# A change to a kernel

A Trainium2 kernel in raw Bass. Each change is traced through the code before it is run; then its result is given, and at the end why.

## The inputs

The reference program's inputs, by name, type and shape:

~~~text
x: float32 [1250, 1024]
src: int32 [40000]
dst: int32 [40000]
L0_gnn_rms_w: float32 [1024]
L0_gnn_W_down: float32 [1024, 256]
L0_gnn_Wl: float32 [256, 256]
L0_gnn_Wr: float32 [256, 256]
L0_gnn_att: float32 [4, 64]
L0_gnn_W_up: float32 [256, 1024]
L0_mix_Wq: float32 [1024, 1024]
L0_mix_bq: float32 [1024]
L0_mix_Wk: float32 [1024, 1024]
L0_mix_bk: float32 [1024]
L0_mix_Wv: float32 [1024, 1024]
L0_mix_bv: float32 [1024]
L0_mix_Wo: float32 [1024, 1024]
L0_mix_bo: float32 [1024]
L0_ffn_gate_w: float32 [512, 1024]
L0_ffn_up_w: float32 [512, 1024]
L0_ffn_down_w: float32 [1024, 512]
L0_ffn_s_in: float32 [1]
L0_ffn_s_in_down: float32 [1]
~~~

## The kernel

This version passes the check below. Parts that the changes do not touch are left out, as marked.

~~~python
import math
from contextlib import ExitStack
import concourse.bass as bass
from concourse import mybir
ALU = mybir.AluOpType
ACT = mybir.ActivationFunctionType
AX = mybir.AxisListType
F32 = mybir.dt.float32
BF16 = mybir.dt.bfloat16
I32 = mybir.dt.int32
U8 = mybir.dt.uint8
P = 128
N = 1250
E = 40000
D = 1024
HID = 256
H = 4
DH = HID // H
MR = DH + 1
HR = DH + 2
SLOPE = 0.2
ROW = H * HR
I = 512
C = 10
NC = 128
NP = NC * C
LAST_ROWS = N - NC * (C - 1)
EP = 125
KB = D // P
R = 6
CAPS = (54, 41, 38, 36, 34, 33, 32, 30, 28, 26)
SLOTS = max(CAPS)
# ... lines 33 to 42 left out
QB = 16
SCALE = (D // 16) ** -0.5
EXPONENT = 0x7F800000
# ... lines 46 to 63 stand in the diff
    out = []
    for c, cap in enumerate(CAPS):
# ... lines 66 to 73 left out
def product_groups():
# ... lines 75 to 77 left out
    g += [("lr", c, "act") for c in range(C)] + [("lin", 0, "act")]
    for kind, eng in (("gram", "act"), ("p", "dve"), ("kv", "dve"), ("t1", "act"), ("t2", "act")):
        for i in range(16):
            if kind == "t2" and i == 8:
                g += [("bias", 0, "dve"), ("bias", 1, "dve")]
# ... lines 83 to 89 stand in the diff
    groups = product_groups()
    index_of = {(k, i): n for n, (k, i, _) in enumerate(groups)}
    taken = []
    count = {"act": 0, "dve": 0}
# ... lines 94 to 96 left out
    with ExitStack() as ctx:
        def sb(name, shape, dt=F32):
            return ctx.enter_context(nc.sbuf_tensor(name, shape, dt))
        def ps(name, shape, dt=F32):
            return ctx.enter_context(nc.psum_tensor(name, shape, dt))
        def sem(name):
            return ctx.enter_context(nc.semaphore(name))
# ... lines 104 to 108 left out
        gnn_dram = nc.dram_tensor("gnn_dram", (NP, HID), F32, kind="Internal").ap()
        gu_dram = nc.dram_tensor("gu_dram", (P, KB, D), BF16, kind="Internal").ap()
        dn_dram = nc.dram_tensor("dn_dram", (P, 4, D), BF16, kind="Internal").ap()
        big_b = sb("big_b", [P, C * D])
        xhat = big_b[0:NC, :].rearrange("p (c d) -> p c d", c=C)
        mat_b = big_b[:, 0:KB * D].rearrange("p (k d) -> p k d", k=KB)
        bv_bc = big_b[:, KB * D:KB * D + D]
        bk_bc = big_b[:, KB * D + D:KB * D + 2 * D]
        xhat_t = sb("xhat_t", [P, KB, NP])
        big_a = sb("big_a", [P, KB * D])
        mat_a = big_a[:, :].rearrange("p (k d) -> p k d", k=KB)
# ... lines 120 to 122 left out
        wslot = [sb(f"wslot{i}", [P, KB * HALF]) for i in range(2)]
        xr_sb = sb("xr_sb", [NC, C, H * MR])
        round_mem = sb("round_mem", [P, 4 * (R + 1) * ROW + SLOTS * H + R * HID])
# ... lines 126 to 131 left out
        m_mem = round_mem[:, 4752:7872]
        prod_mem = round_mem[:, 7872:]
        acc_sb = sb("acc_sb", [NC, C, ROW])
# ... lines 135 to 140 stand in the diff
        ident = sb("ident", [P, P])
        identb = sb("identb", [P, P], BF16)
        placed = sb("placed", [NC, C, 3])
        node_f, start_f, deg_f = (placed[:, :, i] for i in range(3))
# ... lines 145 to 154 left out
        colsum = sb("colsum", [P, KB])
        p0_sb = sb("p0_sb", [P, KB])
        bv_col = sb("bv_col", [P, KB])
        bq_col = sb("bq_col", [P, KB])
# ... lines 159 to 161 left out
        gmax = sb("gmax", [P, 3])
        gs = sb("gs", [P, 3])
# ... lines 164 to 170 stand in the diff
        flags_i = sb("flags_i", [P, 2], I32)
        acc = ps("acc", [P, 4, HALF])
        tp = ps("tp", [P, 2, HALF])
        tpb = ps("tpb", [P, 2, 2 * HALF], BF16)
        x_in = [sem(f"x_in{c}") for c in range(C)]
# ... lines 176 to 182 left out
        gnn_out_sem, gnn_in = sem("gnn_out"), [sem("gnn_in0"), sem("gnn_in1")]
        w_in = [sem("w_in0"), sem("w_in1")]
        table_out = sem("table_out")
# ... lines 186 to 192 stand in the diff
        xg_in = [sem(f"xg_in{i}") for i in range(4)]
# ... lines 194 to 204 left out
        order_done, over_done = sem("order_done"), sem("over_done")
        sort_const, sort_count, sort_sum, sort_row, sort_part, sort_place, sort_src, sort_pick, sort_put, sorted_src = (
            sem(f"sort_{k}") for k in ("const", "count", "sum", "row", "part", "place", "src", "pick", "put", "done"))
        sort_dve, over_tick = sem("sort_dve"), sem("over_tick")
        over_edge, over_near, over_idx, over_xg, over_z, over_e, over_dve = (
            sem(f"over_{k}") for k in ("edge", "near", "idx", "xg", "z", "e", "dve"))
        start_done, idx_done = sem("start_done"), sem("idx_done")
        acc_full = sem("acc_full")
        acc_taken = {"act": sem("acc_taken_act"), "dve": sem("acc_taken_dve")}
# ... lines 214 to 216 left out
        tail_scaled = sem("tail_scaled")
# ... lines 218 to 224 stand in the diff
        gt_tp, gt_taken = sem("gt_tp"), sem("gt_taken")
        base_done = sem("base_done")
        ln2_done = sem("ln2_done")
        x2_full, x2_done = sem("x2_full"), sem("x2_done")
        stats2_done, rstd2_done = sem("stats2_done"), sem("rstd2_done")
        q_done, q_tp, q_taken = sem("q_done"), sem("q_tp"), sem("q_taken")
        gu_full, silu_done, hid_done = sem("gu_full"), sem("silu_done"), sem("hid_done")
# ... lines 232 to 259 stand in the diff
        wt_stage = [prod_mem[:, i * I:(i + 1) * I].bitcast(BF16) for i in range(2)]
        blk_max = xg_mem[:, behind + 2 * D:behind + 2 * D + 256]
# ... lines 262 to 267 left out
        iota_f = m_mem[0:NC, 1344:1344 + 64]
# ... lines 269 to 274 left out
        t_idx = m_mem[0:NC, 1600:1600 + C * SLOTS].rearrange("p (c j) -> p c j", c=C)
# ... lines 276 to 284 left out
        lt_idx = m_mem[0:NC, 2144:2144 + C * SLOTS].rearrange("p (c j) -> p c j", c=C)
# ... lines 286 to 288 left out
        place_of = xg_mem[0:EP, N:2 * N]
# ... lines 290 to 294 left out
        before = m_mem[0:EP, 1600:1600 + EP]
# ... lines 296 to 305 left out
        neigh = m_mem[0:NC, 640:640 + C * SLOTS].bitcast(I32).rearrange("p (c j) -> p c j", c=C)
# ... lines 307 to 316 left out
        for w in (wv_t, wk_t, wo_t, wq):
            for h in range(2):
                uses.append(("mix", w[:, h * HALF:(h + 1) * HALF].rearrange("(k p) d -> p k d", p=P)))
        uses += [("dn", dn_dram), ("gu", gu_dram)]
        read_by = {3 + 2 * i + h: index_of[kind, 11 + 4 * h] + 1
# ... lines 322 to 327 stand in the diff
        @block.sync
        def _(sp):
            sp.dma_start(dst_i, dst.rearrange("(p t) -> p t", t=TC)).then_inc(edges_in, 16)
            with nc.allow_non_contiguous_dma(reason="one value per partition"):
                sp.dma_start(dst_next[0:EP - 1, :], dst[TC:E].rearrange("(p t) -> p t", t=TC)[:, 0:1]).then_inc(edges_in, 16)
                sp.dma_start(dst_next[EP - 1:EP, :], dst[E - 1:E].rearrange("(p t) -> p t", t=1)).then_inc(edges_in, 16)
# ... lines 334 to 350 left out
            for q in range(12):
# ... lines 352 to 366 left out
                if q == 4:
                    sp.wait_ge(acc_taken["act"], taken[index_of["lin", 0]])
                    sp.dma_start(xr_table.rearrange("(c p) f -> p c f", p=NC), xr_sb[:]).then_inc(xr_out, 16)
                    sp.dma_start(msg_table.rearrange("(c p) f -> p c f", p=NC), acc_sb[:]).then_inc(table_out, 16)
                    sp.wait_ge(w_quantized, 1)
                    sp.dma_start(view(2), uses[2][1]).then_inc(w_in[0], 16)
                if q == 8:
                    sp.wait_ge(w_quantized, 2)
                    sp.dma_start(view(3), uses[3][1]).then_inc(w_in[1], 16)
                sp.wait_ge(wq_taken, q + 1)
                st = wt_stage[q % 2]
                if q < 8:
                    sp.dma_start(gu_dram[:, :, q * P:(q + 1) * P], st.rearrange("p (k o) -> p k o", k=KB)).then_inc(wt_out[q % 2], 16)
                else:
                    d = q - 8
                    sp.dma_start(dn_dram[:, :, d * 2 * P:(d + 1) * 2 * P],
                                 st.rearrange("p (k o) -> p k o", k=4)).then_inc(wt_out[q % 2], 16)
            sp.wait_ge(w_quantized, 3)
            sp.dma_start(view(4), uses[4][1]).then_inc(w_in[0], 16)
            sp.wait_ge(acc_full, index_of["gram", 15] + 1)
            sp.dma_start(bv_bc, bv.rearrange("(a d) -> a d", a=1).to_broadcast([P, D])).then_inc(vb_in, 16)
            sp.dma_start(bk_bc, bk.rearrange("(a d) -> a d", a=1).to_broadcast([P, D])).then_inc(vb_in, 16)
            for n in range(5, 11):
                sp.wait_ge(acc_full, read_by[n - 2])
# ... lines 391 to 414 stand in the diff
                sp.dma_start(out[c * NC:c * NC + n, :], base[0:n, c, :]).then_inc(stored, 16)
            sp.wait_ge(stored, 16 * C)
        @block.gpsimd
        def _(pool):
            steps = [0]
            def step(ins):
                steps[0] += 1
                ins.then_inc(pool_step, 1)
                pool.wait_ge(pool_step, steps[0])
# ... lines 424 to 519 left out
            with pool.If(rounds_over > 0):
                pool.wait_ge(wq_tp, 12)
                with pool.Fori(0, rounds_over) as r:
                    for c in range(C):
# ... lines 524 to 530 left out
                        for j in range(R):
# ... lines 532 to 543 stand in the diff
                    if g >= 1:
# ... lines 545 to 550 left out
                lin = xg[g % 4][:, 0:n, DH:ROW:HR]
# ... lines 552 to 583 left out
                rescale(g)
# ... lines 585 to 592 stand in the diff
                if 1 <= c < C:
                    invert_deviation(c)
                if 0 <= k - 1 < C:
                    pool.wait_ge(tail_scaled, k + 2)
                    by_block(hidden, tail_factors[k % 2][1][:, D // QB:], I).then_inc(h_spread, 1)
                if c < C:
                    pool.wait_ge(tail_scaled, k + 2)
                    by_block(ln2[c % 2], tail_factors[k % 2][1][:, 0:D // QB], D).then_inc(q_spread, 1)
# ... lines 601 to 607 stand in the diff
        @block.tensor
        def _(pe):
            done = [0]
            def group(kind, i, products):
                n = index_of[kind, i]
                assert n == done[0]
                done[0] += 1
                if n >= 4:
                    pe.wait_ge(acc_taken[groups[n - 4][2]], taken[n - 4])
                for o, a, b, first, last in products:
                    if first is None:
                        mm = nc.tensor.transpose(o(acc[:, n % 4, :]), a, b)
                    else:
                        mm = nc.tensor.matmul(o(acc[:, n % 4, :]), a, b, start=first, stop=last)
                mm.then_inc(acc_full, 1)
# ... lines 623 to 652 left out
            def turn_weights(first, last):
                for q in range(first, last):
                    pe.wait_ge(wq_done, q + 1)
                    if q >= 2:
                        pe.wait_ge(wq_taken, q - 1)
                    for k in range(KB):
                        mm = nc.tensor.transpose(tpb[:, q % 2, k * P:(k + 1) * P], wq_bf[q % 2][:, k * P:(k + 1) * P], identb[:])
                    mm.then_inc(wq_tp, 1)
            turn_weights(0, 1)
            for c in range(C):
                if c == 2:
                    pe.wait_ge(tot_done, 1)
                    pe.wait_ge(pool_const, 9)
                    nc.tensor.matmul(tp[0:DG_HI, 1, 0:1], tri, tot[:], start=True, stop=True).then_inc(off_done, 1)
                    turn_weights(1, 2)
                pe.wait_ge(acc_taken["act"], taken[index_of["hid", 2 * (c // 2) + 1]])
                group("lr", c, [(lambda a: a[0:NC, :], hid_t[:, k, c * NC:(c + 1) * NC], wlr_sb[:, k, :],
                                 k == 0, k == 1) for k in range(2)])
            pe.wait_ge(watt_done, 1)
# ... lines 672 to 694 stand in the diff
                                       c == 0, c == C - 1) for c in range(C)])
                else:
                    if i == 12:
                        pe.wait_ge(acc_taken["act"], taken[index_of["gram", 3]])
                    group("gram", i, [(lambda a, k=k: a[:, k * P:(k + 1) * P], mat_a[:, k, m * P:(m + 1) * P], ident[:], None, None)
                                      for k in range(4)])
                turn_due("gram", i)
            def halves_in(kind, i, first_use):
                if i in (0, 4):
                    n = first_use + i // 4
                    pe.wait_ge(w_in[n % 2], 16 * (n // 2 + 1))
            def mul(kind, i, first_use, source):
                halves_in(kind, i, first_use)
                h, m = ORDER[kind][i]
                w = view(first_use + h)
                group(kind, i, [(lambda a: a, source[:, k, m * P:(m + 1) * P], w[:, k, :], k == 0, k == KB - 1)
                                for k in range(KB)])
            for i in range(16):
                if i == 0:
                    pe.wait_ge(acc_taken["act"], taken[index_of["gram", 7]])
                if i == 8:
                    pe.wait_ge(acc_taken["act"], taken[index_of["gram", 15]])
                if i == 6:
                    pe.wait_ge(colsum_done, 1)
                    group("p0", 0, [(lambda a, j=j: a[:, j:j + 1], view(3 + j // 4)[:, k, (j % 4) * P:(j % 4 + 1) * P],
                                     colsum[:, k:k + 1], k == 0, k == KB - 1) for j in range(KB) for k in range(KB)])
                mul("p", i, 3, mat_a)
                turn_due("p", i)
            for i in range(16):
                if i in (0, 8):
                    pe.wait_ge(acc_taken["dve"], taken[index_of["p", 11 if i == 0 else 15]])
                mul("kv", i, 5, mat_b)
            for i in range(16):
                if i in (0, 8):
                    pe.wait_ge(acc_taken["dve"], taken[index_of["kv", 11 if i == 0 else 15]])
                mul("t1", i, 7, mat_a)
            for i in range(16):
                if i in (0, 8):
# ... lines 733 to 754 stand in the diff
                pe.wait_ge(gnn_in[0 if c < 2 else 1], 16)
# ... lines 756 to 775 stand in the diff
                    pe.wait_ge(q_taken, c)
                for k in range(KB):
                    mm = nc.tensor.transpose(tpb[:, 0, k * P:k * P + NC], q_bf[c % 2][:, k * P:(k + 1) * P], identb[0:NC, 0:NC])
# ... lines 779 to 784 stand in the diff
                    for k in range(KB):
                        mm = nc.tensor.matmul(acc[0:NC, 2 + h, :], q_t[c % 2][:, k, 0:NC], wgu_sb[:, k, h * HALF:(h + 1) * HALF],
                                              start=(k == 0), stop=(k == KB - 1))
                mm.then_inc(gu_full, 1)
            def down(c):
# ... lines 790 to 792 left out
                for k in range(4):
                    mm = nc.tensor.transpose(tpb[:, 1, k * P:k * P + NC], h_bf[c % 2][:, k * P:(k + 1) * P], identb[0:NC, 0:NC])
# ... lines 795 to 798 left out
                else:
                    pe.wait_ge(gt_taken, C)
                for h in range(2):
                    for k in range(4):
# ... lines 803 to 829 stand in the diff
        def due(engine, g):
            return [n for n in round_of if groups[n][2] == engine
                    and (round_of[n] == g if g is not None else round_of[n] > LAST)]
        @block.scalar
        def _(act):
# ... lines 835 to 844 left out
            def piece(q):
                act.wait_ge(wq_tp, q + 1)
                if q >= 2:
                    act.wait_ge(wt_out[q % 2], 16 * (q // 2))
                if q < 8:
                    nc.scalar.copy(wt_stage[q % 2], tpb[:, q % 2, :]).then_inc(wq_taken, 1)
                else:
                    nc.scalar.copy(wt_stage[q % 2].rearrange("p (i j o) -> p j i o", i=4, j=2),
                                   tpb[:, q % 2, :].rearrange("p (j i o) -> p j i o", i=4, j=2)).then_inc(wq_taken, 1)
            def take(n):
# ... lines 855 to 870 left out
                elif kind == "lin":
# ... lines 872 to 876 left out
                    ins.then_inc(t, 1)
                elif kind == "gram":
                    m, h = GRAM[i]
                    nc.scalar.copy(mat_a[:, m, h * HALF:(h + 1) * HALF], a).then_inc(t, 1)
                elif kind == "t1":
                    h, m = ORDER["t1"][i]
                    nc.scalar.copy(mat_b[:, m, h * HALF:(h + 1) * HALF], a).then_inc(t, 1)
# ... lines 884 to 892 stand in the diff
                    nc.scalar.copy(xhat_t[:, 4 * h:4 * h + 4, c * NC:(c + 1) * NC],
                                   tp[:, h, 0:4 * NC].rearrange("p (k n) -> p k n", k=4)).then_inc(xt_taken, 1)
# ... lines 895 to 900 left out
            for c in range(C):
                if c == 2:
# ... lines 903 to 915 stand in the diff
                with act.Fori(0, rounds_over) as r:
# ... lines 917 to 939 left out
            for k in range(-1, C + 1):
                if 1 <= k + 1 < C:
                    normalize(k + 1)
# ... lines 943 to 948 stand in the diff
                c = k - 1
                if 0 <= c < C:
# ... lines 951 to 953 left out
                    nc.scalar.copy(h_t[c % 2][:, :, 0:NC], tpb[:, 1, 0:4 * P].rearrange("p (k n) -> p k n", k=4)[:, :, 0:NC]).then_inc(h_taken, 1)
# ... lines 955 to 961 left out
        def _(dve):
            steps = [0]
            def step(ins):
                steps[0] += 1
                ins.then_inc(dve_step, 1)
                dve.wait_ge(dve_step, steps[0])
# ... lines 968 to 985 left out
            def round_to_fp4(v, to, t):
# ... lines 987 to 989 left out
                step(nc.vector.scalar_tensor_tensor(to, t, -1.5 * 2.0 ** 22, v, ALU.mult, ALU.add))
                return nc.vector.tensor_scalar(to, to, FP4_MAX, -FP4_MAX, ALU.min, ALU.max)
# ... lines 992 to 998 stand in the diff
                dve.wait_ge(x_in[c], 16)
                nc.vector.bn_stats(stats[:, 0, :], xhat[:, c, 0:HALF])
# ... lines 1001 to 1036 left out
            def weight_max(n):
                dve.wait_ge(w_in[n % 2], 16 * (n // 2 + 1))
                if n >= 1:
                    dve.wait_ge(gmax_done, n)
                step(block_max(blk_max, wslot[n % 2][:, :]))
                nc.vector.tensor_reduce(wmax[:], blk_max, AX.X, ALU.max).then_inc(wmax_done, 1)
            def weight_scale(n):
                dve.wait_ge(gmax_done, n + 1)
                step(nc.vector.reciprocal(cscale[:, n:n + 1], gmax[:, n:n + 1]))
                step(nc.vector.tensor_scalar(gs[:, n:n + 1], cscale[:, n:n + 1], FP8_MAX * FP4_MAX, None, ALU.mult))
            def piece_scales(q):
                n, i = divmod(q, 4)
                if q >= 3:
                    dve.wait_ge(wq_done, q - 2)
                scales(blk_max[:, i * 64:(i + 1) * 64], gs[:, n:n + 1], w_factors[q % 3], (qs[:, 0], qs[:, 1])).then_inc(w_scaled, 1)
            def piece_rounded(q):
                dve.wait_ge(w_spread, q + 1)
                if q >= 2:
                    dve.wait_ge(wq_tp, q - 1)
                round_to_fp4(wslot[(q // 4) % 2][:, (q % 4) * D:(q % 4 + 1) * D], wq_bf[q % 2], wt).then_inc(w_rounded, 1)
            def weight_end(n):
                dve.wait_ge(w_rounded, 4 * n + 4)
                s = s_in_bc[:, 0:1] if n < 2 else s_in_bc[:, 1:2]
                step(nc.vector.tensor_scalar(cscale[:, n:n + 1], gs[:, n:n + 1], s, None, ALU.mult))
                nc.vector.reciprocal(cscale[:, n:n + 1], cscale[:, n:n + 1]).then_inc(w_quantized, 1)
# ... lines 1062 to 1114 left out
            with dve.If(unordered > 0):
# ... lines 1116 to 1136 left out
                with dve.Fori(0, TC) as t:
# ... lines 1138 to 1140 left out
                    nc.vector.tensor_tensor(place_of, place_of, is_node, ALU.add).then_inc(sort_dve, 1)
                    dve.wait_ge(sort_dve, 4 * t + (begun + 2))
                    nc.vector.scalar_tensor_tensor(is_node, is_node, 1.0, place_of, ALU.mult, ALU.mult,
                                                   accum_out=place_1).then_inc(sort_dve, 1)
                    dve.wait_ge(sort_dve, 4 * t + (begun + 3))
                    nc.vector.tensor_copy(place_f[:, bass.ds(t, 1)], place_1).then_inc(sort_dve, 1)
                    dve.wait_ge(sort_dve, 4 * t + (begun + 4))
# ... lines 1148 to 1175 stand in the diff
                a = acc[:, n % 4, :]
                t = acc_taken["dve"]
                if kind in ORDER:
                    h, m = ORDER[kind][i]
                    cols = slice(h * HALF, (h + 1) * HALF)
                if kind == "p0":
                    nc.vector.scalar_tensor_tensor(p0_sb[:], bv_col[:], float(N), a[:, 0:KB], ALU.mult, ALU.add).then_inc(t, 1)
                elif kind == "p":
                    dve.wait_ge(vb_in, 32)
                    nc.vector.scalar_tensor_tensor(mat_b[:, m, cols], bv_bc[:, cols], colsum[:, m:m + 1], a,
                                                   ALU.mult, ALU.add).then_inc(t, 1)
                elif kind == "kv":
                    nc.vector.scalar_tensor_tensor(mat_a[:, m, cols], bk_bc[:, cols], p0_sb[:, m:m + 1], a,
                                                   ALU.mult, ALU.add).then_inc(t, 1)
# ... lines 1190 to 1197 stand in the diff
            def add_receiver(g):
# ... lines 1199 to 1219 left out
            with dve.If(rounds_over > 0):
# ... lines 1221 to 1231 left out
                with dve.Fori(0, rounds_over) as r:
                    for c in range(C):
# ... lines 1234 to 1255 left out
                        for j in range(R + 1):
                            of = xg[0][:, j, :] if j < R else acc_sb[:, c, :]
                            ins = nc.vector.tensor_tensor(xg[0][:, j, :].rearrange("p (h d) -> p h d", d=HR), of.rearrange("p (h d) -> p h d", d=HR),
# ... lines 1259 to 1264 left out
                    assert seq[0] == LINKS, seq
# ... lines 1266 to 1273 stand in the diff
                step(nc.vector.bn_stats(stats[:, 1, :], base[:, c, HALF:D]))
# ... lines 1275 to 1375 left out
~~~

## The check

Each version is built for the chip and then run in the instruction-level simulator with its race detector on. The run must end, and the outputs must be finite and agree with the reference within bounds. A version can fail by a data race, a semaphore race, a deadlock, NaN or inf, wrong values, a read of memory that it has not written, or a refusal by the build. The simulator fills memory that was never written with NaN and refuses most reads of bytes that still belong to an earlier tile.

## Change 1, to the kernel above

~~~diff
--- before.py
+++ after.py
@@ -46,18 +46,17 @@
 TIE_UP = 1.0 + 2.0 ** -22
 HALF = 512
 NH2 = NP // 5
-GRAM_AT, GROUP_STEP = 126.0, {"gram": 9.5, "p0": 27.0, "base": 8.4, "bias": 8.4}
-ROUND_0_AT, ROUND_STEP = 260.0, 9.4
+PRODUCTS_AT, GROUP_STEP = 240.0, {"p0": 26.0}
+ROUND_0_AT, ROUND_STEP = 288.0, 9.55
 LOW, HIGH = range(4), range(4, 8)
 GRAM = [(m, 1) for m in range(8)] + [(m, 0) for m in range(8)]
 FROM_HIGH = [(0, m) for m in HIGH] + [(1, m) for m in HIGH] + [(0, m) for m in LOW] + [(1, m) for m in LOW]
 FROM_LOW = [(0, m) for m in LOW] + [(1, m) for m in LOW] + [(0, m) for m in HIGH] + [(1, m) for m in HIGH]
 ORDER = {"p": FROM_HIGH, "kv": FROM_LOW, "t1": FROM_LOW,
-         "t2": [(4 * h + m, n) for n in range(2) for h in range(2) for m in range(4)],
-         "base": ([(c, 0) for c in range(4)] + [(c, 1) for c in range(4)]
-                  + [(c, h) for c in range(4, C) for h in range(2)])}
-TURNED_AFTER = {("gram", 5): 4, ("gram", 6): 5, ("gram", 7): 6, ("gram", 9): 7, ("gram", 10): 8, ("gram", 11): 9,
-                ("gram", 15): 10, ("p", 0): 11}
+         "t2": [(4 * h + m, n) for n in range(2) for h in range(2) for m in range(4)]}
+TURNED_AFTER = {("lin", 0): 2, ("gram", 2): 3, ("gram", 6): 4, ("gram", 7): 5, ("gram", 8): 6, ("gram", 10): 7,
+                ("gram", 15): 8, ("p", 1): 9, ("p", 2): 10, ("p", 4): 11}
+ADDED = [0, 1, C - 1] + list(range(2, C - 1))
 def rows(c):
     return NC if c < C - 1 else LAST_ROWS
 def rounds():
@@ -83,7 +82,6 @@
             if kind == "p" and i == 6:
                 g.append(("p0", 0, "dve"))
             g.append((kind, i, eng))
-    g += [("base", i, "act") for i in range(2 * C)]
     return g
 def gps_layer(nc, x, src, dst, rms_w, w_down, wl, wr, att, w_up, wq, bq, wk_t, bk, wv_t, bv,
               wo_t, bo, gate_w, up_w, down_w, s_in, s_in_down, out):
@@ -135,6 +133,7 @@
         z = sb("z", [NC, 3, R + 1, H])
         pz = sb("pz", [NC, 2, R + 1, H])
         idx = sb("idx", [NC, C, SLOTS], I32)
+        idx_junk = idx[:].rearrange("p c j -> p (c j)")[:, 0:NP // 4].bitcast(BF16)
         unused = sb("unused", [NC, C, SLOTS], U8)
         att_sb = sb("att_sb", [P, H, DH])
         watt = sb("watt", [P, 4, H])
@@ -164,7 +163,7 @@
         cscale = sb("cscale", [P, 3])
         tot = sb("tot", [DG_HI, 1])
         top_first = sb("top_first", [NC, C, H])
-        ones_row = sb("ones_row", [1, P])
+        colsum2 = sb("colsum2", [P, KB, 2])
         tick = sb("tick", [P, 2])
         flags = sb("flags", [P, 2])
         flags_all = sb("flags_all", [P, 2])
@@ -186,7 +185,6 @@
         vb_in = sem("vb_in")
         bo_in = sem("bo_in")
         tail_w_in = sem("tail_w_in")
-        tail_x_in = [sem("tail_x_in0"), sem("tail_x_in1")]
         wt_out = [sem("wt_out0"), sem("wt_out1")]
         stored = sem("stored")
         neigh_in = sem("neigh_in")
@@ -218,7 +216,7 @@
         q_spread, q_rounded = sem("q_spread"), sem("q_rounded")
         h_spread, h_rounded = sem("h_spread"), sem("h_rounded")
         wq_done, wq_tp, wq_taken = sem("wq_done"), sem("wq_tp"), sem("wq_taken")
-        colsum_done = sem("colsum_done")
+        colsum_done, colsum2_done = sem("colsum_done"), sem("colsum2_done")
         lin_done, rescaled = sem("lin_done"), sem("rescaled")
         z_done, e_done, mul_done, sum_done = sem("z_done"), sem("e_done"), sem("mul_done"), sem("sum_done")
         gnn_norm = sem("gnn_norm")
@@ -232,28 +230,28 @@
         h_done, h_tp, h_taken = sem("h_done"), sem("h_tp"), sem("h_taken")
         down_full, y_done = sem("down_full"), sem("y_done")
         base = xhat
-        bias_row = big_b[0:1, (C - 1) * D:C * D]
-        wup_sb = big_a[:, 0:2 * D].rearrange("p (k d) -> p k d", k=2)
-        x_tile = [big_a[0:NC, (2 + i) * D:(3 + i) * D] for i in range(2)]
-        ln2 = [big_a[0:NC, (4 + i) * D:(5 + i) * D] for i in range(2)]
-        qa = big_a[0:NC, 6 * D:7 * D]
-        silu = [big_a[0:NC, 7 * D + i * I:7 * D + (i + 1) * I] for i in range(2)]
-        tail_mem = xhat_t[:, :, :].rearrange("p k n -> p (k n)")
-        hidden = tail_mem[0:NC, 0:I]
-        q_bf = [tail_mem[0:NC, (1 + i) * I:(2 + i) * I].bitcast(BF16) for i in range(2)]
-        q_t = [tail_mem[:, (3 + i) * I:(4 + i) * I].bitcast(BF16).rearrange("p (k n) -> p k n", k=KB) for i in range(2)]
-        h_bf = [tail_mem[0:NC, 5 * I + i * 256:5 * I + (i + 1) * 256].bitcast(BF16) for i in range(2)]
-        h_t = [tail_mem[:, 6 * I + i * 256:6 * I + (i + 1) * 256].bitcast(BF16).rearrange("p (k n) -> p k n", k=4)
+        bias_bc = base[:, C - 1, :]
+        tail_mem = round_mem
+        silu = [tail_mem[0:NC, i * I:(i + 1) * I] for i in range(2)]
+        x_last = tail_mem[0:LAST_ROWS, 0:D]
+        ln2 = [tail_mem[0:NC, (1 + i) * D:(2 + i) * D] for i in range(2)]
+        qa = tail_mem[0:NC, 3 * D:4 * D]
+        hidden = tail_mem[0:NC, 4 * D:4 * D + I]
+        q_bf = [tail_mem[0:NC, (9 + i) * I:(10 + i) * I].bitcast(BF16) for i in range(2)]
+        q_t = [tail_mem[:, (11 + i) * I:(12 + i) * I].bitcast(BF16).rearrange("p (k n) -> p k n", k=KB) for i in range(2)]
+        h_bf = [tail_mem[0:NC, 13 * I + i * 256:13 * I + (i + 1) * 256].bitcast(BF16) for i in range(2)]
+        h_t = [tail_mem[:, 14 * I + i * 256:14 * I + (i + 1) * 256].bitcast(BF16).rearrange("p (k n) -> p k n", k=4)
                for i in range(2)]
-        gnn_tr = tail_mem[:, 7 * I:7 * I + 2 * NP].rearrange("p (k n) -> p k n", k=2)
+        gnn_tr = xr_sb[:, :, :].rearrange("p c f -> p (c f)")[:, 0:2 * NP].rearrange("p (k n) -> p k n", k=2)
         NB = (D + I) // QB
-        blocks_of = tail_mem[0:NC, 7 * I + 2 * NP:7 * I + 2 * NP + 8 * NB].rearrange("p (a b) -> p a b", a=8)
+        blocks_of = tail_mem[0:NC, 15 * I:15 * I + 8 * NB].rearrange("p (a b) -> p a b", a=8)
         tail_max, tail_g = blocks_of[:, 0], blocks_of[:, 1]
         tail_factors = [(blocks_of[:, 4 + 2 * i], blocks_of[:, 5 + 2 * i]) for i in range(2)]
         gnn_out = [xr_sb[:, c, 0:HID] for c in range(C)]
         gnn_nat = [acc_sb[:, c, 0:HID] for c in range(C)]
         wgu_sb = wslot[1][:, :].bitcast(BF16).rearrange("p (k d) -> p k d", k=KB)
         wdn_sb = wslot[0][:, 0:4 * I].bitcast(BF16).rearrange("p (k d) -> p k d", k=4)
+        wup_sb = wslot[0][:, 4 * I:4 * I + 2 * D].rearrange("p (k d) -> p k d", k=2)
         behind = (R + 1) * ROW
         wt = xg_mem[:, behind:behind + D]
         wq_bf = [xg_mem[:, behind + D + i * I:behind + D + (i + 1) * I].bitcast(BF16) for i in range(2)]
@@ -322,6 +320,8 @@
                    for i, kind in enumerate(("p", "kv", "t1", "t2")) for h in range(2)}
         def view(n, d=HALF):
             return wslot[n % 2][:, :].rearrange("p (k d) -> p k d", d=d)
+        def base_bank(c):
+            return 2 if c == 1 else 0
         def top_slot(g):
             return ROUNDS[g][2] if g <= LAST else R
         block = ctx.enter_context(nc.Block())
@@ -391,24 +391,20 @@
                 sp.dma_start(view(n), uses[n][1]).then_inc(w_in[n % 2], 16)
                 if n == 8:
                     sp.wait_ge(acc_taken["dve"], taken[index_of["kv", 15]])
-                    sp.dma_start(bias_row, bo.rearrange("(a d) -> a d", a=1)).then_inc(bo_in, 16)
+                    sp.dma_start(bias_bc, bo.rearrange("(a d) -> a d", a=1).to_broadcast([P, D])).then_inc(bo_in, 16)
             sp.wait_ge(acc_full, read_by[10])
             sp.wait_ge(wt_out[0], 16 * 6)
             sp.wait_ge(wt_out[1], 16 * 6)
             sp.dma_start(wdn_sb, dn_dram).then_inc(tail_w_in, 16)
             sp.dma_start(wgu_sb, gu_dram).then_inc(tail_w_in, 16)
+            sp.dma_start(wup_sb, w_up.rearrange("(k p) d -> p k d", p=P)).then_inc(tail_w_in, 16)
             sp.wait_ge(acc_full, len(groups))
-            sp.dma_start(wup_sb, w_up.rearrange("(k p) d -> p k d", p=P)).then_inc(tail_w_in, 16)
-            for c in range(C):
-                if c == 2:
-                    sp.wait_ge(gnn_out_sem, 16 * C)
-                    for i, cs in enumerate((slice(0, 2), slice(2, C))):
-                        sp.dma_start(acc_sb[:, cs, 0:HID],
-                                     gnn_dram.rearrange("(c p) f -> p c f", p=NC)[:, cs, :]).then_inc(gnn_in[i], 16)
-                if c >= 2:
-                    sp.wait_ge(base_done, c - 1)
-                n = rows(c)
-                sp.dma_start(x_tile[c % 2][0:n, :], x[c * NC:c * NC + n, :]).then_inc(tail_x_in[c % 2], 16)
+            for c in range(C - 1):
+                sp.dma_start(base[:, c, :], x[c * NC:(c + 1) * NC, :]).then_inc(x_in[c], 16)
+            sp.wait_ge(gnn_out_sem, 16 * C)
+            for i, cs in enumerate((slice(0, 2), slice(2, C))):
+                sp.dma_start(acc_sb[:, cs, 0:HID], gnn_dram.rearrange("(c p) f -> p c f", p=NC)[:, cs, :]).then_inc(gnn_in[i], 16)
+            sp.dma_start(x_last, x[(C - 1) * NC:N, :]).then_inc(x_in[C - 1], 16)
             for c in range(C):
                 sp.wait_ge(y_done, c + 1)
                 n = rows(c)
@@ -532,12 +528,15 @@
                             pool.indirect_dma_start(xg[0][:, j, :], None, msg_table,
                                                     bass.IndirectOffsetOnAxis(idx_over[:, j:j + 1], 0)).then_inc(over_xg, 16)
                 pool.wait_ge(over_done, 1)
-            def add_x(c):
-                if c < C:
-                    if c == 0:
-                        pool.wait_ge(acc_taken["act"], count["act"])
-                    pool.wait_ge(tail_x_in[c % 2], 16 * (c // 2 + 1))
-                    nc.gpsimd.tensor_tensor(base[:, c, :], base[:, c, :], x_tile[c % 2], ALU.add).then_inc(base_done, 1)
+            def add_bias(i):
+                if i < C:
+                    c = ADDED[i]
+                    n = rows(c)
+                    if i == 0:
+                        pool.wait_ge(acc_taken["dve"], count["dve"])
+                    pool.wait_ge(x_in[c], 32)
+                    nc.gpsimd.tensor_tensor(base[0:n, c, :], x_last if c == C - 1 else base[:, c, :], bias_bc[0:n, :],
+                                            ALU.add).then_inc(base_done, 1)
             def complete(g):
                 c, j0, n, first, _ = ROUNDS[g]
                 if first:
@@ -585,8 +584,8 @@
             for c in range(C):
                 if LAST_OF[c] + 5 > LAST:
                     send_attention(c)
-            add_x(0)
-            add_x(1)
+            for i in range(3):
+                add_bias(i)
             invert_deviation(0)
             for k in range(-1, C + 1):
                 c = k + 1
@@ -601,7 +600,7 @@
                 if 0 <= k - 1 < C:
                     pool.wait_ge(h_rounded, k)
                     by_block(h_bf[(k - 1) % 2], tail_factors[k % 2][0][:, D // QB:], I).then_inc(h_done, 1)
-                add_x(k + 3)
+                add_bias(k + 4)
                 if c < C:
                     pool.wait_ge(q_rounded, c + 1)
                     by_block(q_bf[c % 2], tail_factors[k % 2][0][:, 0:D // QB], D).then_inc(q_done, 1)
@@ -672,23 +671,26 @@
             group("lin", 0, [(lambda a, c=c: a[0:NC, 2 * H * c:2 * H * (c + 1)], hid_t[:, k, c * NC:(c + 1) * NC],
                               watt[:, 2 * k:2 * k + 2, :].rearrange("p a h -> p (a h)"), k == 0, k == 1)
                              for c in range(C) for k in range(2)])
-            turn_weights(2, 4)
-            pe.wait_ge(order_done, 1)
-            unordered = pe.value_load(flags_i[0:1, 0:1], min_val=0, max_val=1)
-            with pe.If(unordered > 0):
-                pe.wait_ge(sort_const, 3)
-                pe.wait_ge(sort_count, 2)
-                for i in range(2):
-                    mm = nc.tensor.matmul(tp[0:EP, i, :], before, place_of[:, i * HALF:(i + 1) * HALF], start=True, stop=True)
-                mm.then_inc(sort_sum, 1)
-                pe.wait_ge(sort_part, 1)
-                nc.tensor.matmul(tp[0:EP, 0, 0:N - 2 * HALF], before, place_of[:, 2 * HALF:N], start=True, stop=True).then_inc(sort_sum, 1)
-                pe.wait_ge(sort_part, 2)
             def turn_due(kind, i):
                 q = TURNED_AFTER.get((kind, i))
                 if q is not None:
                     turn_weights(q, q + 1)
+            def sum_places():
+                pe.wait_ge(order_done, 1)
+                unordered = pe.value_load(flags_i[0:1, 0:1], min_val=0, max_val=1)
+                with pe.If(unordered > 0):
+                    pe.wait_ge(sort_const, 3)
+                    pe.wait_ge(sort_count, 2)
+                    for i in range(2):
+                        mm = nc.tensor.matmul(tp[0:EP, i, :], before, place_of[:, i * HALF:(i + 1) * HALF], start=True, stop=True)
+                    mm.then_inc(sort_sum, 1)
+                    pe.wait_ge(sort_part, 1)
+                    nc.tensor.matmul(tp[0:EP, 0, 0:N - 2 * HALF], before, place_of[:, 2 * HALF:N], start=True, stop=True).then_inc(sort_sum, 1)
+                    pe.wait_ge(sort_part, 2)
+            turn_due("lin", 0)
             for i in range(16):
+                if i == 4:
+                    sum_places()
                 m, h = GRAM[i]
                 if i < 12:
                     group("gram", i, [(lambda a: a, xhat[:, c, m * P:(m + 1) * P], xhat[:, c, h * HALF:(h + 1) * HALF],
@@ -733,22 +735,33 @@
                     pe.wait_ge(acc_taken["act"], taken[index_of["t1", 11 if i == 0 else 15]])
                 if i == 8:
                     for h in range(2):
-                        group("bias", h, [(lambda a: a[0:1, :], bq_col[:, k:k + 1], mat_b[:, k, h * HALF:(h + 1) * HALF],
+                        group("bias", h, [(lambda a: a, bq_col[:, k:k + 1].to_broadcast([P, P]), mat_b[:, k, h * HALF:(h + 1) * HALF],
                                            k == 0, k == KB - 1) for k in range(KB)])
                 halves_in("t2", i, 9)
                 to, nb = ORDER["t2"][i]
                 h, mb = divmod(to, 4)
                 group("t2", i, [(lambda a: a, view(9 + h)[:, k, mb * P:(mb + 1) * P], mat_b[:, k, nb * HALF:(nb + 1) * HALF],
                                  k == 0, k == KB - 1) for k in range(KB)])
-            for i in range(2 * C):
-                if i in (0, 4):
-                    pe.wait_ge(acc_taken["act"], taken[index_of["t2", 7 if i == 0 else 15]])
-                if i == 0:
-                    pe.wait_ge(acc_taken["dve"], taken[index_of["bias", 1]])
-                c, h = ORDER["base"][i]
-                cols = slice(h * HALF, (h + 1) * HALF)
-                group("base", i, [(lambda a: a[0:NC, :], xhat_t[:, k, c * NC:(c + 1) * NC], mat_a[:, k, cols], k == 0, False)
-                                  for k in range(KB)] + [(lambda a: a[0:NC, :], ones_row[:, 0:NC], bias_row[:, cols], False, True)])
+            def base_half(c, h):
+                to = acc[0:NC, base_bank(c) + h, :]
+                for k in range(KB):
+                    nc.tensor.matmul(to, xhat_t[:, k, c * NC:(c + 1) * NC], mat_a[:, k, h * HALF:(h + 1) * HALF],
+                                     start=(k == 0), stop=False)
+            def base_product(c):
+                pe.wait_ge(x2_done, 1 if c == 2 else c)
+                for h in range(2):
+                    base_half(c, h)
+            def up(c):
+                pe.wait_ge(gt_taken, c + 1)
+                for h in range(2):
+                    for k in range(2):
+                        mm = nc.tensor.matmul(acc[0:NC, base_bank(c) + h, :], gnn_tr[:, k, c * NC:(c + 1) * NC],
+                                              wup_sb[:, k, h * HALF:(h + 1) * HALF], start=False, stop=(k == 1))
+                mm.then_inc(x2_full, 1)
+            assert len(groups) % 4 == 0
+            for c, h, i in ((0, 0, 12), (1, 0, 14), (0, 1, 15), (1, 1, 15)):
+                pe.wait_ge(acc_taken["act"], taken[index_of["t2", i]])
+                base_half(c, h)
             def turn_attention(c):
                 if c >= 2:
                     pe.wait_ge(gt_taken, c - 1)
@@ -756,20 +769,10 @@
                 for k in range(2):
                     mm = nc.tensor.transpose(tp[:, c % 2, k * NC:(k + 1) * NC], gnn_nat[c][:, k * P:(k + 1) * P], ident[0:NC, 0:NC])
                 mm.then_inc(gt_tp, 1)
-            pe.wait_ge(acc_taken["act"], count["act"])
             turn_attention(0)
+            turn_attention(1)
             pe.wait_ge(tail_w_in, 48)
-            def up(c):
-                if c >= 1:
-                    pe.wait_ge(x2_done, c)
-                else:
-                    pe.wait_ge(acc_taken["act"], count["act"])
-                pe.wait_ge(gt_taken, c + 1)
-                for h in range(2):
-                    for k in range(2):
-                        mm = nc.tensor.matmul(acc[0:NC, h, :], gnn_tr[:, k, c * NC:(c + 1) * NC],
-                                              wup_sb[:, k, h * HALF:(h + 1) * HALF], start=(k == 0), stop=(k == 1))
-                mm.then_inc(x2_full, 1)
+            up(0)
             def turn_q(c):
                 pe.wait_ge(q_done, c + 1)
                 if c >= 1:
@@ -779,6 +782,7 @@
                 mm.then_inc(q_tp, 1)
             def gate_up(c):
                 pe.wait_ge(q_taken, c + 1)
+                pe.wait_ge(x2_done, 2)
                 if c >= 1:
                     pe.wait_ge(hid_done, c)
                 for h in range(2):
@@ -803,27 +807,29 @@
                         mm = nc.tensor.matmul(tp[0:NC, h, :], h_t[c % 2][:, k, 0:NC], wdn_sb[:, k, h * HALF:(h + 1) * HALF],
                                               start=(k == 0), stop=(k == 3))
                 mm.then_inc(down_full, 1)
-            up(0)
-            for c in range(1, C):
+            for c in range(2, C):
                 turn_attention(c)
+            up(1)
             for k in range(-1, C + 1):
-                if 0 <= k + 2 < C:
-                    up(k + 2)
+                if k != 0 and max(k, 0) + 2 < C:
+                    base_product(max(k, 0) + 2)
+                    up(max(k, 0) + 2)
                 if 0 <= k < C:
                     gate_up(k)
                 if 0 <= k - 1 < C:
                     down(k - 1)
                 if 0 <= k + 1 < C:
                     turn_q(k + 1)
-        round_of, freed, at = {}, {}, GRAM_AT
-        for n in range(index_of["gram", 0], len(groups)):
+        round_of, freed, at = {}, {}, PRODUCTS_AT
+        early = {index_of["p", i]: 273.0 + 3 * i for i in range(3)}
+        for n in range(index_of["p", 0], len(groups)):
             kind, i, _ = groups[n]
             at = max(at, freed.get(n - 4, 0))
-            at += GROUP_STEP.get(kind, 7.6) if kind != "gram" or i < 12 else 2.0
+            at += GROUP_STEP.get(kind, 7.3)
             if (kind, i) in TURNED_AFTER:
                 at += 1.0
-            if kind == "gram":
-                freed[n] = at + 1.5
+            if n in early:
+                freed[n] = max(at, early[n]) + 1.0
                 continue
             round_of[n] = max(0, math.ceil((at - ROUND_0_AT) / ROUND_STEP))
             freed[n] = max(at, ROUND_0_AT + round_of[n] * ROUND_STEP) + 1.5
@@ -884,9 +890,6 @@
                 elif kind == "t2":
                     to, nb = ORDER["t2"][i]
                     nc.scalar.activation(mat_a[:, to, nb * HALF:(nb + 1) * HALF], a, ACT.Copy, scale=SCALE).then_inc(t, 1)
-                elif kind == "base":
-                    c, h = ORDER["base"][i]
-                    nc.scalar.copy(base[:, c, h * HALF:(h + 1) * HALF], a[0:NC, :]).then_inc(t, 1)
             for c in range(C):
                 for h in range(2):
                     act.wait_ge(xt_tp, 2 * c + h + 1)
@@ -903,13 +906,20 @@
                     piece(1)
                 take(index_of["lr", c])
             take(index_of["lin", 0])
-            for q in range(2, 4):
-                piece(q)
+            piece(TURNED_AFTER["lin", 0])
             for i in range(16):
                 take(index_of["gram", i])
                 if ("gram", i) in TURNED_AFTER:
                     piece(TURNED_AFTER["gram", i])
-            piece(TURNED_AFTER["p", 0])
+                if 3 <= i < 11:
+                    for h in range(2):
+                        ins = nc.scalar.activation(idx_junk, xhat_t[:, i - 3, h * (NP // 2):(h + 1) * (NP // 2)], ACT.Identity,
+                                                   accum_out=colsum2[:, i - 3, h:h + 1])
+                        ins.then_inc(colsum2_done, 1)
+                        act.wait_ge(colsum2_done, 2 * (i - 3) + h + 1)
+            for i in range(16):
+                if ("p", i) in TURNED_AFTER:
+                    piece(TURNED_AFTER["p", i])
             act.wait_ge(order_done, 2)
             rounds_over = act.value_load(flags_i[0:1, 1:2], min_val=0, max_val=E)
             with act.If(rounds_over > 0):
@@ -943,6 +953,8 @@
                 c = k
                 if 0 <= c < C:
                     act.wait_ge(gu_full, c + 1)
+                    if c == 0:
+                        act.wait_ge(base_done, 3)
                     if c >= 2:
                         act.wait_ge(hid_done, c - 1)
                     nc.scalar.activation(silu[c % 2], acc[0:NC, 2, :], ACT.Silu, scale=cscale[0:NC, 0:1]).then_inc(silu_done, 1)
@@ -992,7 +1004,6 @@
             def block_max(to, v):
                 return nc.vector.tensor_reduce(to, v.rearrange("p (b i) -> p b i", i=QB), AX.X, ALU.max,
                                                apply_absolute_value=True)
-            nc.vector.memset(ones_row[:], 1.0)
             for c in range(C):
                 nc.vector.memset(cap_f[:, c:c + 1], float(CAPS[c]))
             for c in range(C):
@@ -1148,28 +1159,6 @@
                 nc.vector.tensor_scalar(place_i, place_f, -1.0, None, ALU.add).then_inc(sort_place, 1)
                 dve.wait_ge(sort_place, 1)
                 dve.wait_ge(sort_put, 16 * TC)
-            for n in (1, 2):
-                weight_max(n)
-                weight_scale(n)
-                piece_scales(4 * n)
-                for q in range(4 * n, 4 * n + 4):
-                    if q < 4 * n + 3:
-                        piece_scales(q + 1)
-                    if q == 10:
-                        dve.wait_ge(neigh_in, 16 * C)
-                        node_b = node_f.unsqueeze(2).to_broadcast([NC, C, SLOTS])
-                        deg_b = deg_f.unsqueeze(2).to_broadcast([NC, C, SLOTS])
-                        slot_b = iota_f[:, 0:SLOTS].unsqueeze(1).to_broadcast([NC, C, SLOTS])
-                        step(nc.vector.tensor_tensor(t_idx, neigh, node_b, ALU.subtract))
-                        step(nc.vector.tensor_tensor(lt_idx, slot_b, deg_b, ALU.is_lt))
-                        step(nc.vector.tensor_tensor(t_idx, t_idx, lt_idx, ALU.mult))
-                        step(nc.vector.tensor_tensor(unused[:], slot_b, deg_b, ALU.is_gt))
-                        nc.vector.tensor_tensor(idx[:], t_idx, node_b, ALU.add).then_inc(idx_done, 1)
-                    piece_rounded(q)
-                weight_end(n)
-            for k in range(KB):
-                ins = nc.vector.tensor_reduce(colsum[:, k:k + 1], xhat_t[:, k, :], AX.X, ALU.add)
-            ins.then_inc(colsum_done, 1)
             def take(n):
                 kind, i, _ = groups[n]
                 dve.wait_ge(acc_full, n + 1)
@@ -1190,8 +1179,32 @@
                 elif kind == "bias":
                     dve.wait_ge(bo_in, 16)
                     cols = slice(i * HALF, (i + 1) * HALF)
-                    nc.vector.scalar_tensor_tensor(bias_row[:, cols], a[0:1, :], SCALE, bias_row[:, cols],
+                    nc.vector.scalar_tensor_tensor(bias_bc[:, cols], a, SCALE, bias_bc[:, cols],
                                                    ALU.mult, ALU.add).then_inc(t, 1)
+            for n in (1, 2):
+                weight_max(n)
+                weight_scale(n)
+                piece_scales(4 * n)
+                for q in range(4 * n, 4 * n + 4):
+                    if q < 4 * n + 3:
+                        piece_scales(q + 1)
+                    if q == 10:
+                        dve.wait_ge(neigh_in, 16 * C)
+                        node_b = node_f.unsqueeze(2).to_broadcast([NC, C, SLOTS])
+                        deg_b = deg_f.unsqueeze(2).to_broadcast([NC, C, SLOTS])
+                        slot_b = iota_f[:, 0:SLOTS].unsqueeze(1).to_broadcast([NC, C, SLOTS])
+                        step(nc.vector.tensor_tensor(t_idx, neigh, node_b, ALU.subtract))
+                        step(nc.vector.tensor_tensor(lt_idx, slot_b, deg_b, ALU.is_lt))
+                        step(nc.vector.tensor_tensor(t_idx, t_idx, lt_idx, ALU.mult))
+                        step(nc.vector.tensor_tensor(unused[:], slot_b, deg_b, ALU.is_gt))
+                        dve.wait_ge(colsum2_done, 2 * KB)
+                        nc.vector.tensor_tensor(idx[:], t_idx, node_b, ALU.add).then_inc(idx_done, 1)
+                        nc.vector.tensor_tensor(colsum[:], colsum2[:, :, 0], colsum2[:, :, 1], ALU.add).then_inc(colsum_done, 1)
+                    piece_rounded(q)
+                    if q >= 10:
+                        for i in ((0,), (1, 2))[q - 10]:
+                            take(index_of["p", i])
+                weight_end(n)
             m4 = msum.rearrange("p (j h d) -> p j h d", j=R, d=DH)
             m_flat = msum.rearrange("p (j f) -> p j f", j=R)
             att_b = att_sb[0:NC].rearrange("p h d -> p (h d)").unsqueeze(1).to_broadcast([NC, R, HID])
@@ -1266,8 +1279,8 @@
                 dve.nop().then_inc(over_done, 1)
             def residual(c):
                 dve.wait_ge(x2_full, c + 1)
-                dve.wait_ge(base_done, c + 1)
-                nc.vector.tensor_tensor(base[:, c, :].rearrange("p (a b) -> p a b", a=2), acc[0:NC, 0:2, :],
+                dve.wait_ge(base_done, ADDED.index(c) + 1)
+                nc.vector.tensor_tensor(base[:, c, :].rearrange("p (a b) -> p a b", a=2), acc[0:NC, base_bank(c):base_bank(c) + 2, :],
                                         base[:, c, :].rearrange("p (a b) -> p a b", a=2), ALU.add).then_inc(x2_done, 1)
                 dve.wait_ge(x2_done, c + 1)
                 nc.vector.bn_stats(stats[:, 0, :], base[:, c, 0:HALF])
~~~

### Trace

1. The hunks in order.
- Constants: the schedule model changes; `ORDER["base"]` goes; `TURNED_AFTER` is rewritten; `ADDED` is new.
- `product_groups`: the 20 "base" groups go.
- Buffers: `idx_junk` (bytes of `idx`) and `colsum2` are new; `ones_row` goes. Semaphores: `tail_x_in` goes, `colsum2_done` comes.
- Tail views: `tail_mem` moves from `xhat_t` to `round_mem`; `gnn_tr` moves to `xr_sb`; `wup_sb` to `wslot[0]`; `bias_bc` is `base[:, C - 1, :]`; `x_last` is `tail_mem` columns 0:1024.
- `base_bank`: banks 2,3 for c=1, else 0,1.
- sync: broadcast bias load, x into `base`, then `x_last`.
- gpsimd: `add_bias` replaces `add_x`, with shifted indices.
- tensor: `sum_places` moves to gram 4; the bias matmuls get a broadcast left operand; base products accumulate in `acc` together with `up`.
- `round_of` model: starts at p, with p 0 to 2 `early`.
- scalar: pieces move, column sums are added, silu 0 gains a `base_done` wait.
- vector: the weight loop moves below `take`, takes p 0 to 2 inside it and makes `colsum`; `residual` uses `base_bank`.

2. PSUM groups. `assert len(groups) % 4 == 0` runs at build. The visible groups are lr 10, lin 1, gram 16, p 16, p0 1, kv 16, t1 16, t2 16, bias 2, which is 94. The hid lines are left out, but `taken[index_of["hid", 2 * (c // 2) + 1]]` reaches 9 at c=9, so ten hid groups give 104, a multiple of 4. Then t2 12, 13, 14, 15 sit in banks 0, 1, 2, 3. The tuples `((0, 0, 12), (1, 0, 14), (0, 1, 15), (1, 1, 15))` wait for the takers of exactly those banks (t2 15 covers 13), and `mat_a` columns 0:512 were finished by t2 7. No bank is written early.

3. Accumulation across `base_half` and `up`. `base_half` gives `start=(k == 0)` on its first matmul and `up` adds with `start=False`. The Trainium skill (PSUM) says a first matmul clears the bits of its whole bank and later ones add where bits are set. Each bank carries one open group, so the sum holds. Product 2 reuses banks 0,1 after `x2_done` 1; product 3 waits for 3. `gate_up(0)` writes banks 2,3 and now waits `x2_done` 2, after residual 1. That closes.

4. Column sums. `idx_junk` is 320 int32 words seen as 640 bf16; each input is 640 columns; both fit. ACT emits two ops for each of i=3..10, 16 in all, each followed by a wait. DVE waits `dve.wait_ge(colsum2_done, 2 * KB)`, which is 16, before it writes `idx` or reads `colsum2`. PE needs `colsum_done` 1 only at p 6. The writers exist and the counts agree.

5. Does the new turning schedule still complete? `TURNED_AFTER` now ends `("gram", 15): 8, ("p", 1): 9, ("p", 2): 10, ("p", 4): 11`. Earlier, 11 followed p 0.
 First trip: lin 0 turns 2, on `wq_done` 3 and `wq_taken` 1; ACT runs piece(2) after lin. Middle trip: gram 15 turns 8, on `wq_done` 9 and `wq_taken` 7; piece(6) and piece(7) follow gram 8 and 10. Both flow.
 DVE at q=10 waits `wq_tp` 9 (turns 0 to 8), rounds, then takes p 0. At q=11 it waits `wq_tp` 10, which turn 9 after p 1 gives; then it takes p 1 and p 2, and `weight_end(2)` brings `w_quantized` to 3. So DVE is not blocked there.

6. The last trip: turn 11 comes in `turn_due("p", 4)`, after `mul("p", 4, 3, mat_a)`. That call first runs `halves_in`: i=4 gives n = 3 + 1 = 4, so PE executes `pe.wait_ge(w_in[0], 48)`. Who makes `w_in[0]` reach 48? Uses 0, 2 and 4 share `w_in[0]`, 16 each; the third is `sp.dma_start(view(4), uses[4][1]).then_inc(w_in[0], 16)`.

7. On sync that line stands below `for q in range(12):`, and each trip has `sp.wait_ge(wq_taken, q + 1)`. For q=11 this is `wq_taken` 12. Only ACT's `piece` increments `wq_taken`, once a piece; the twelfth is piece(11), which begins `act.wait_ge(wq_tp, 12)`. `wq_tp` 12 is turn 11 on PE, after p 4.
 Could another load satisfy the wait? Lines 352 to 366 are left out but unchanged, and the only printed loads after use 4 start at n=5, further down the same queue. `w_in[0]` can hold just 32 then. Could PE reach turn 11 otherwise? Its stream is in order: p 3, then the wait. Could ACT release piece(11) sooner? It needs `wq_tp` 12.
 The cycle is closed: PE at p 4 waits for view(4); sync waits for `wq_taken` 12; ACT waits for `wq_tp` 12; PE would give that after p 4. In the old code turn 11 followed p 0, which uses only view(3), issued at q == 8, so no cycle stood there.

8. Remaining places: bias addition. `ADDED` is [0, 1, 9, 2, ..., 8]. At i=2 the add writes `base[0:98, 9, :]` and reads `bias_bc[0:98, :]`, which is the same memory. At i=3, c=2, it reads `bias_bc[0:128, :]`, whose rows 0 to 97 now hold x_last plus bias. Columns c=2 to 8 would thus gain x_last. This lies in the tail, after all products, so it would be met later than step 7.

9. Tail memory. `blocks_of` ends at 15*512 + 8*96 = 8448 of 9144 columns in `round_mem`; `wup_sb` ends at 4096 of 4096; `gnn_tr` needs 2560 of 2600 columns and is filled after `gnn_out_sem` 160 through `gnn_in`. Silu 0 overwrites `x_last` only after `base_done` 3. These close.

10. Weighing. The cycle of step 7 holds on every schedule, since each link is an in-order queue and a unique incrementer. It comes before the wrong bias of step 8. The forecast is that the run stops with PE waiting at p 4, sync at `wq_taken` 12 and ACT at `wq_tp` 12: a deadlock.

Verdict before the run: it deadlocks (chance of passing: 2 in 100).

### Result

The version deadlocked.

~~~text
DeadlockException: Deadlock detected!
simulate(): machine quiescent with 7 timeline(s) still parked — deadlock:
  Core 0: SP waits for ACT, ACT waits for PE, PE waits for SP.
  The program has branches, so an instruction said to be still to come may never run.
  Core 0: SP is stuck at I-119 (DMACopy, kernel.py:382): wq_taken (Sem194) is 11 and must be >= 12. ACT I-4856 (TensorCopy, kernel.py:858) would add 1, but comes 1 instruction after I-4855, where ACT is stuck.
  Core 0: ACT is stuck at I-4855 (EventSemaphore, just before kernel.py:858): wq_tp (Sem193) is 11 and must be >= 12. PE I-3306 (Matmult, kernel.py:658) would add 1, but comes 17 instructions after I-3288, where PE is stuck.
  Core 0: PE is stuck at I-3288 (EventSemaphore, just before kernel.py:620): w_in0 (Sem124) is 32 and must be >= 48. SP I-121 (DMACopy, kernel.py:385) would add 16, but comes 1 instruction after I-119, where SP is stuck; 3 more instructions would add to it.
  Core 0: PL is stuck at I-420 (TensorTensor, kernel.py:423): w_rounded (Sem186) is 11 and must be >= 12. DVE I-7573 (TensorScalarPtr, kernel.py:1003) would add 1, but comes 6 instructions after I-7562, where DVE is stuck.
  Core 0: DVE is stuck at I-7562 (TensorScalarPtr, kernel.py:1174): vb_in (Sem127) is 0 and must be >= 32. SP I-123 (DMACopy, kernel.py:387) would add 16, but comes 2 instructions after I-119, where SP is stuck; 1 more instruction would add to it.
~~~

## Trying a fix

Step 7 found the ring behind SP's `wq_taken` 11 of 12, ACT's `wq_tp` 11 of 12 and PE's `w_in0` 32 of 48. DVE's line shows a second one: `take` of p 0 needs `vb_in` 32, but SP issues both bias loads only after `w_quantized` 3, which `weight_end(2)` raises after that take. The new `("p", 4): 11` and the takes inside the weight loop set these off. SP must load `bv_bc` and `bk_bc` once gram 15 is done, and `view(4)` after `w_quantized` 3 but before `wq_taken` 12; moving loads keeps the new schedule. Step 8's bias overwrite needs tile 9 added last. Its x must then outlive `silu`; the columns of `xhat_t` for tile 0 hold exactly 8 * 128 values and are free after `x2_full` 1.

~~~diff
--- before.py
+++ after.py
@@ -57,5 +57,5 @@
 TURNED_AFTER = {("lin", 0): 2, ("gram", 2): 3, ("gram", 6): 4, ("gram", 7): 5, ("gram", 8): 6, ("gram", 10): 7,
                 ("gram", 15): 8, ("p", 1): 9, ("p", 2): 10, ("p", 4): 11}
-ADDED = [0, 1, C - 1] + list(range(2, C - 1))
+ADDED = list(range(C))
 def rows(c):
     return NC if c < C - 1 else LAST_ROWS
@@ -234,5 +234,5 @@
         tail_mem = round_mem
         silu = [tail_mem[0:NC, i * I:(i + 1) * I] for i in range(2)]
-        x_last = tail_mem[0:LAST_ROWS, 0:D]
+        x_last = xhat_t[0:LAST_ROWS, :, 0:NC]
         ln2 = [tail_mem[0:NC, (1 + i) * D:(2 + i) * D] for i in range(2)]
         qa = tail_mem[0:NC, 3 * D:4 * D]
@@ -374,4 +374,11 @@
                     sp.wait_ge(w_quantized, 2)
                     sp.dma_start(view(3), uses[3][1]).then_inc(w_in[1], 16)
+                if q == 9:
+                    sp.wait_ge(acc_full, index_of["gram", 15] + 1)
+                    sp.dma_start(bv_bc, bv.rearrange("(a d) -> a d", a=1).to_broadcast([P, D])).then_inc(vb_in, 16)
+                    sp.dma_start(bk_bc, bk.rearrange("(a d) -> a d", a=1).to_broadcast([P, D])).then_inc(vb_in, 16)
+                if q == 11:
+                    sp.wait_ge(w_quantized, 3)
+                    sp.dma_start(view(4), uses[4][1]).then_inc(w_in[0], 16)
                 sp.wait_ge(wq_taken, q + 1)
                 st = wt_stage[q % 2]
@@ -382,9 +389,4 @@
                     sp.dma_start(dn_dram[:, :, d * 2 * P:(d + 1) * 2 * P],
                                  st.rearrange("p (k o) -> p k o", k=4)).then_inc(wt_out[q % 2], 16)
-            sp.wait_ge(w_quantized, 3)
-            sp.dma_start(view(4), uses[4][1]).then_inc(w_in[0], 16)
-            sp.wait_ge(acc_full, index_of["gram", 15] + 1)
-            sp.dma_start(bv_bc, bv.rearrange("(a d) -> a d", a=1).to_broadcast([P, D])).then_inc(vb_in, 16)
-            sp.dma_start(bk_bc, bk.rearrange("(a d) -> a d", a=1).to_broadcast([P, D])).then_inc(vb_in, 16)
             for n in range(5, 11):
                 sp.wait_ge(acc_full, read_by[n - 2])
@@ -405,5 +407,6 @@
             for i, cs in enumerate((slice(0, 2), slice(2, C))):
                 sp.dma_start(acc_sb[:, cs, 0:HID], gnn_dram.rearrange("(c p) f -> p c f", p=NC)[:, cs, :]).then_inc(gnn_in[i], 16)
-            sp.dma_start(x_last, x[(C - 1) * NC:N, :]).then_inc(x_in[C - 1], 16)
+            sp.wait_ge(x2_full, 1)
+            sp.dma_start(x_last, x[(C - 1) * NC:N, :].rearrange("n (k d) -> n k d", k=KB)).then_inc(x_in[C - 1], 16)
             for c in range(C):
                 sp.wait_ge(y_done, c + 1)
@@ -536,5 +539,7 @@
                         pool.wait_ge(acc_taken["dve"], count["dve"])
                     pool.wait_ge(x_in[c], 32)
-                    nc.gpsimd.tensor_tensor(base[0:n, c, :], x_last if c == C - 1 else base[:, c, :], bias_bc[0:n, :],
+                    to = base[0:n, c, :].rearrange("p (k d) -> p k d", k=KB)
+                    nc.gpsimd.tensor_tensor(to, x_last if c == C - 1 else to,
+                                            bias_bc[0:n, :].rearrange("p (k d) -> p k d", k=KB),
                                             ALU.add).then_inc(base_done, 1)
             def complete(g):
~~~

At q 9, `wq_taken` 9 implies that gram 15 is done, so `vb_in` reaches 32 without p 0. At q 11, `w_quantized` 3 needs only p 0 to 2 and turn 9, so PE gets 48 before turn 11. Adds in tile order keep the bias whole until tile 9. New risks are a detector that treats the strided `xhat_t` write as overlapping PE reads, and left-out waits in the tail or rounds that the deadlock hid. Chance of passing: 66 in 100.

The patched version passed the check.

The run confirms that both rings are gone, with turn 11 left after p 4; the patched version was not run on a chip. The patch cures them by moving loads. It gives up the third place of tile 9 in `ADDED`, and the early load of `x_last` now waits for `x2_full` 1. `act.wait_ge(base_done, 3)` before `silu` 0 no longer guards `x_last`. No run tested the bias hunks alone.

## Why change 1 failed

The rule comes from the code: each queue runs in order, and a wait ends only when its increment comes, so a load may not stand behind a wait that needs that load's own reader. Before the change, turn 11 followed p 0 and the takes of p followed the weight loop, so neither ring could close.

A chip would hang too: the debugging page of the Trainium skill names unsatisfiable semaphore waits as a cause of hangs.

The trace in hindsight. The forecast was right. Steps 6 and 7 decided it. Step 5 is false in "So DVE is not blocked there": at q=10 the take of p 0 waits for bias loads that stand below sync's loop, so DVE reaches neither q=11 nor the `weight_end(2)` that step 5 has it run. That second cycle was missed. Step 8's fault, the bias overwritten at its third addition, was never reached by the failing run, and no run shows it alone; the patched version does not have it, since it adds column 9 last. Step 2 rested on the left-out hid groups to reach 104. The result confirms that the left-out sync lines do not supply the third `w_in0` increment in time.

To carry over. When a transpose or a take moves later or earlier among products, list every wait in front of it, the weight and bias loads included, and check that the queue issuing those loads is not itself held before them, in a loop or at a single wait, by something that needs that transpose or take.
